# A change to a kernel

A Trainium2 kernel in raw Bass. Each change is traced through the code before it is run; then its result is given, and at the end why.

## The inputs

From the reference program:

~~~python
kernel_name = 'mk_xattn_seq_d2_seqx_r4_09ae41'
~~~

The reference program's inputs, by name, type and shape:

~~~text
x: float32 [2, 1024, 256]
ctx_1024: float32 [2, 77, 256]
L0_xattn_Wq1: float32 [256, 256]
L0_xattn_Wkv1: float32 [256, 512]
L0_xattn_Wo1: float32 [256, 256]
L0_xattn_bo1: float32 [256]
L0_xattn_Wq2: float32 [256, 256]
L0_xattn_Wkv2: float32 [256, 512]
L0_xattn_Wo2: float32 [256, 256]
L0_xattn_bo2: float32 [256]
L0_xattn_Wff1: float32 [256, 2048]
L0_xattn_bff1: float32 [2048]
L0_xattn_Wff2: float32 [1024, 256]
L0_xattn_bff2: float32 [256]
L0_xattn_ln1_s: float32 [256]
L0_xattn_ln1_b: float32 [256]
L0_xattn_ln2_s: float32 [256]
L0_xattn_ln2_b: float32 [256]
L0_xattn_ln3_s: float32 [256]
L0_xattn_ln3_b: float32 [256]
L1_xattn_Wq: float32 [256, 256]
L1_xattn_bq: float32 [256]
L1_xattn_Wk: float32 [256, 256]
L1_xattn_bk: float32 [256]
L1_xattn_Wv: float32 [256, 256]
L1_xattn_bv: float32 [256]
L1_xattn_Wfc: float32 [256, 256]
L1_xattn_bfc: float32 [256]
L1_xattn_norm_w: float32 [256]
~~~

## The kernel

This version passes the check below. Parts that the changes do not touch are left out, as marked.

~~~python
from contextlib import ExitStack
import numpy as np
import concourse.bass as bass
# ... lines 4 to 10 stand in the diff
AX = mybir.AxisListType
P = 128
B, S, D = 2, 1024, 256
T = B * S
NC = D // P
TILES = T // P
BLK = 512
BLOCKS = T // BLK
TPB = BLK // P
H, DH = 16, 16
HG = 4
GROUPS = B * H // HG
GPB = GROUPS // B
# ... lines 24 to 46 stand in the diff
N_COLS = 34
ROW_BO1, ROW_BO2, ROW_BFF2, ROW_W, ROW_BFC = range(5)
def build(nc, a):
    with ExitStack() as ctx:
        ends, sizes = {}, {}
        def sb(name, shape, dt=F32):
            t = ctx.enter_context(nc.sbuf_tensor(name, shape, dt))
            ends[name] = nc.sbuf_base
            sizes[name] = int(np.prod(shape[1:])) * mybir.dt.size(dt)
            return t
        def over(name, old, shape, dt, start=0):
            return nc.alloc_sbuf_tensor_at(name, shape, dt, offset=ends[old] - sizes[old] + start)
        def sem(name):
# ... lines 60 to 68 stand in the diff
        xT = sb("xT", [P, NC, T])
        wkv1, wo1 = sb("wkv1", [P, NC, 2 * D]), sb("wo1", [P, NC, D])
        wq2, wkv2, wo2 = sb("wq2", [P, NC, D]), sb("wkv2", [P, NC, 2 * D]), sb("wo2", [P, NC, D])
        wff1, wff2 = sb("wff1", [P, NC, 2 * F]), sb("wff2", [P, FC, D])
        early = sb("early", [P, 5 * NC * D + 4 * 2 * D])
        wql, wkT, wvT, wfcT, wq1 = (early[:, i * NC * D:(i + 1) * NC * D].rearrange("p (c n) -> p c n", c=NC) for i in range(5))
        vstage = early[:, 5 * NC * D:5 * NC * D + 8 * D].rearrange("p (t h d) -> p t h d", t=4, h=H)
# ... lines 76 to 97 stand in the diff
        wff1_lo = over("wff1_lo", "wff1", [P, NC, 2, FC, P], F32R)
        wff1_v = wff1[:, :, :].rearrange("p c (i f n) -> p c i f n", i=2, f=FC)
# ... lines 100 to 114 stand in the diff
        s1 = probs[:, :, :, :].rearrange("p a b c -> p (a b c)")[:, 0:BLOCKS * TPB * CTX].rearrange(
            "p (r t n) -> p r t n", r=BLOCKS, t=TPB)
        p1T = sb("p1T", [P, BLOCKS, BLK])
# ... lines 118 to 124 stand in the diff
        w_in = {n: sem(f"{n}_in") for n in ("cols", "rows", "wqkv1", "wo1", "w2", "wo2", "wff", "wl1", "ctx", "k2")}
        k_in = [sem(f"k_in{i}") for i in range(2)]
        q_in = [[sem(f"q_in{h}{i}") for i in range(2)] for h in range(2)]
        v_in = [sem(f"v_in{i}") for i in range(2)]
        m_in = [sem("m_in0"), sem("m_in1")]
        q2_in = [[sem(f"q2_in{h}{i}") for i in range(4)] for h in range(2)]
        m2_in = [sem(f"m2_in{i}") for i in range(4)]
        part_out = [sem(f"part_out{i}") for i in range(RING)]
        v_out = [sem(f"v_out{i}") for i in range(2)]
        y_out = sem("y_out")
        pool_step, c_bq = sem("pool_step"), sem("c_bq")
# ... lines 136 to 142 stand in the diff
            sem(n) for n in ("w1_hi", "w1_lo", "w2_split", "x_hi_done", "x_lo_done", "hid_hi_done", "hid_lo_done"))
        s_full, s_red = sem("s_full"), sem("s_red")
        st_full, exp_done = sem("st_full"), sem("exp_done")
        pv_done, out_copied, out_turned = sem("pv_done"), sem("out_copied"), sem("out_turned")
        m_step, m_turned, m_copied = (sem(n) for n in ("m_step", "m_turned", "m_copied"))
        rec_done, att_done = sem("rec_done"), sem("att_done")
        s2_full, s2_red = sem("s2_full"), sem("s2_red")
        y_full, y_added, bias_added = sem("y_full"), sem("y_added"), sem("bias_added")
# ... lines 151 to 156 stand in the diff
# ... lines 157 to 159 left out
            return (g[0], 1) if g[1] == 0 else (g[0] + 1, 0)
# ... lines 161 to 166 stand in the diff
        TURNS += [(X3, blk) for blk in range(BLOCKS)]
# ... lines 168 to 173 left out
        def proj_bank(u):
            return (4 if u < PROJ_2 else CHAIN) + u % 2
        def part(u):
            return (part_1 if u < PROJ_2 else part_2)[:, u % RING, :, 0:width(u)]
# ... lines 178 to 188 left out
        LINEAR, GATE, WIDE = 4, 5, (0, 1, 6, 7)
# ... lines 190 to 198 left out
        def st_bank(g, k, h):
            tail = isinstance(g[0], int) and g == (LAST_PAIR, 1) and k >= LEAD
            return (ST, ST + 1, 0, 1)[h] if tail else ST + h % 2
        EARLY = 2
        LEAD = 4
        PROJ = [(k, o, blk) for blk in range(2) for k in "qk" for o in range(NC)]
        PROJ_B0 = len(PROJ)
        PROJ += [("k2", o, 0) for o in range(NC)]
        PROJ_K2 = len(PROJ)
# ... lines 208 to 212 left out
        def first_of(blk):
            return TPB * blk if blk < 2 else PROJ_K2 + TPB * (blk - 2)
        def width(u):
            return B * CTX if PROJ[u][0] == "k2" else BLK
# ... lines 217 to 223 left out
        def _(eng):
# ... lines 225 to 237 left out
            eng.dma_start(wkv2[:, :, :], chunks(a["Wkv2"])).then_inc(w_in["w2"], 16)
            for t, n in ((wql, "Wq"), (wkT, "WkT"), (wvT, "WvT"), (wfcT, "WfcT")):
                eng.dma_start(t[:, :, :], chunks(a[n])).then_inc(w_in["wl1"], 16)
            eng.dma_start(rows[:, :, :], a["rows"].partition_broadcast(P)).then_inc(w_in["rows"], 16)
# ... lines 242 to 248 stand in the diff
                elif kind == "k":
                    dst = k_d[NC * (blk // 2) + o, :, :, BLK * (blk % 2):BLK * (blk % 2) + BLK]
                else:
                    dst = {"q": q_d, "q2": q2_d}[kind][blk % 2, NC * (blk // 2) + o]
                eng.dma_start(dst.rearrange("i r n -> r i n"), part(u)).then_inc(part_out[slot], 16)
            def store_v(t):
                eng.wait_ge(v_done, t + 2)
# ... lines 256 to 296 stand in the diff
                    for u in range(PROJ_B0, PROJ_K2):
                        store_parts(u)
                for i in range(TPB):
                    store_parts(first_of(blk) + i)
# ... lines 301 to 325 left out
            self_group((LAST_PAIR, 0), False)
# ... lines 327 to 337 stand in the diff
            parts_stored(eng, half)
            load_q2(0)
            load_q2(1)
            eng.wait_ge(st_full, 64 * GROUPS)
# ... lines 342 to 358 left out
            for blk in range(BLOCKS):
                if blk < BLOCKS - 1:
                    eng.wait_ge(l_out, TPB * (blk + 1))
                else:
# ... lines 363 to 369 stand in the diff
            def alone(ins):
# ... lines 371 to 387 stand in the diff
            alone(eng.memset(p1T[:, :, :], 0.0))
            assert done[0] == CONSTS
            eng.wait_ge(w_in["rows"], 16)
            for n, row in enumerate((ROW_BO1, ROW_BO2, ROW_BFF2)):
# ... lines 392 to 395 left out
                if n == 1:
                    eng.wait_ge(w_in["wff"], 32)
                    eng.wait_ge(pv_done, 16 * GROUPS)
                    for f in range(0, FC, 2):
# ... lines 400 to 402 left out
                        eng.tensor_tensor(wff2_lo[:, f:f + 2, :], w, hi.bitcast(F32), ALU.subtract).then_inc(w2_split, 1)
                        eng.wait_ge(w2_split, f + 2)
                if n == 0:
# ... lines 406 to 415 stand in the diff
                    eng.tensor_tensor(x[:, i, :], x[:, i, :], rows[:, ROW_W, :], ALU.mult).then_inc(l_out, 1)
        @block.tensor
        def _(eng):
# ... lines 419 to 467 left out
            def values(t):
                if t >= 2:
                    eng.wait_ge(v_done, t - 1)
                for c in range(NC):
                    mm_ = eng.matmul(ps[:, 6 + t % 2, 0:D], xT[:, c, P * t:P * t + P], wkv1[:, c, D:2 * D],
                                     start=(c == 0), stop=(c == NC - 1))
                mm_.then_inc(v_full, 1)
# ... lines 475 to 481 stand in the diff
                    eng.wait_ge(q_in[half][slot], 16 * RUNS * (g[0] + 1))
                for i in range(2):
# ... lines 484 to 492 stand in the diff
            eng.sem_inc(out_turned, EARLY)
            eng.wait_ge(pool_step, IDENTS_SET)
            turn(LN1, 0)
            eng.wait_ge(w_in["wqkv1"], 32)
# ... lines 497 to 537 left out
            for b in range(B):
                setup(CTX, D, [(ctxT[:, c, cut[b]], wkv2[:, c, D:2 * D]) for c in range(NC)])
            for w in (wkT, wvT):
                for o in range(NC):
# ... lines 542 to 549 stand in the diff
            setup(P, B * CTX, [(bq_wide[:, c, :], kT[:, c, :]) for c in range(NC)])
            eng.wait_ge(w_in["rows"], 16)
            for b in range(B):
# ... lines 553 to 585 left out
            def scores_t(g, k, h, first=False):
# ... lines 587 to 593 stand in the diff
                elif k > LEAD:
                    eng.wait_ge(exp_done, 64 * G + 4 * k + h - 3)
                elif h < 2:
# ... lines 597 to 604 stand in the diff
                eng.wait_ge(exp_done, 64 * G + 4 * k + 4)
                if k == 0:
                    eng.wait_ge(v_in[slot], 16 * (g[0] + 1))
# ... lines 608 to 613 left out
            def turn_out(e, half, m_before):
                eng.wait_ge(out_copied, e + 1)
                eng.wait_ge(m_copied, m_before)
                for t in range(TPB):
                    mm_ = eng.transpose(ps[:, MISC, P * t:P * t + P], outT[:, half, P * t:P * t + P], ident[:, :])
# ... lines 619 to 627 stand in the diff
                four = scores(lead_g, j) if lead or k < LEAD else iter(())
                for h, n in enumerate((3, 1, 0, 0)):
                    scores_t(g, k, h, first)
# ... lines 631 to 662 left out
            self_group((LAST_PAIR, 1), lead=False, chain=chain(0, 0))
# ... lines 664 to 687 stand in the diff
                eng.wait_ge(out_copied, 2 * GROUPS + 2 * G + half)
                for h in range(HG):
                    mm_ = eng.matmul(ps[32 * h:32 * h + 32, PV, :], v2[0:CTXP, b, G % GPB, 32 * h:32 * h + 32],
                                     probs[0:CTXP, half, h, :], start=True, stop=True)
                mm_.then_inc(pv_done, 1)
            def turn_out_2(G, half):
# ... lines 694 to 696 left out
                eng.wait_ge(m_copied, 2 * GROUPS + min(G + 2 + half, GROUPS))
                for t in range(TPB):
# ... lines 699 to 712 stand in the diff
                    weigh_2(G - 1, 1)
# ... lines 714 to 721 left out
# ... lines 722 to 728 stand in the diff
# ... lines 729 to 795 left out
            for n in range(FC * BLOCKS + FF_LAG):
                if n < FC * BLOCKS:
                    widen(n)
# ... lines 799 to 805 stand in the diff
# ... lines 806 to 825 left out
        def _(eng):
            def turn_copy(phase, blk):
                for c in range(NC):
# ... lines 829 to 834 left out
                    else:
                        i = COL_LN + 4 * (LN1, LN2, LN3).index(phase)
                        eng.activation(xT[:, c, BLK * blk:BLK * blk + BLK], src, ACT.Identity,
                                       scale=cols[:, i + c:i + c + 1], bias=cols[:, i + 2 + c:i + 3 + c]).then_inc(turn_done, 1)
            def high(u):
                n, slot = width(u), u % RING
# ... lines 841 to 850 stand in the diff
                    eng.wait_ge(v_out[t // 2 % 2], 16 * (t // 4))
                eng.activation(vstage[:, t % 4, :, 0:DH], ps[:, 6 + t % 2, 0:D].rearrange("p (h d) -> p h d", h=H),
                               ACT.Copy).then_inc(v_done, 1)
            eng.wait_ge(w_in["cols"], 16)
            turn_copy(LN1, 0)
            eng.wait_ge(pool_step, V_PADS_SET)
            for blk in range(BLOCKS):
                if blk == 2:
# ... lines 859 to 881 stand in the diff
                su[0] += 1
                eng.wait_ge(su_full, k + 1)
                src = view(ps[0:m, 6 + k % 2, 0:n])
# ... lines 885 to 901 left out
            def chain(n, b):
# ... lines 903 to 906 left out
# ... lines 907 to 927 stand in the diff
                for h in (2 * pr, 2 * pr + 1):
# ... lines 929 to 935 stand in the diff
                eng.activation(outT[:, half, :], ps[:, PV, :], ACT.Copy).then_inc(out_copied, 1)
            def step(g, k, lead=True, first=False):
# ... lines 938 to 967 left out
# ... lines 968 to 978 stand in the diff
                               ACT.Copy).then_inc(x_hi_done, 1)
# ... lines 980 to 993 stand in the diff
                eng.wait_ge(out_turned, EARLY + e - 1)
                eng.activation(outT[:, half, :], ps[:, PV, :], ACT.Copy).then_inc(out_copied, 1)
# ... lines 996 to 1089 left out
        def _(eng):
# ... lines 1091 to 1103 left out
            def root_steps(v, y, w, h, scale, e, ready=None):
# ... lines 1105 to 1109 left out
                for i in range(3):
# ... lines 1111 to 1114 left out
                    ins = eng.scalar_tensor_tensor(out=y, in0=w, scalar=1.5, in1=y, op0=ALU.add, op1=ALU.mult)
# ... lines 1116 to 1140 left out
                    pass
# ... lines 1142 to 1178 stand in the diff
# ... lines 1179 to 1186 left out
            for blk in range(2):
                eng.wait_ge(x_in[blk + 2], 16)
# ... lines 1189 to 1205 stand in the diff
                eng.tensor_scalar(bq_wide[:, c, :], ones[:, :], cols[:, COL_BQ + c:COL_BQ + c + 1], None,
                                  ALU.mult).then_inc(c_bq, 1)
# ... lines 1208 to 1215 left out
            for blk in range(2, BLOCKS):
                for i in range(TPB):
                    u = first_of(blk) + i
# ... lines 1219 to 1225 stand in the diff
                k = TILES * n + i
# ... lines 1227 to 1229 left out
            def chain(n, b):
# ... lines 1231 to 1250 left out
                u = PROJ_2 + 2 * NC * b
# ... lines 1252 to 1269 stand in the diff
                    reduce_(g, k + 16 - LEAD)
                elif lead:
# ... lines 1272 to 1314 left out
            def w1_low(f):
                lo, w, hi = (v[:, :, :, f, :] for v in (wff1_lo, wff1_v, wff1_hi))
                eng.wait_ge(w1_hi, f + 1)
                eng.tensor_tensor(lo, w, hi.bitcast(F32), ALU.subtract).then_inc(w1_lo, 1)
            def x_low(blk):
# ... lines 1320 to 1341 stand in the diff
                    attended_2(G - 1, 1)
# ... lines 1343 to 1349 stand in the diff
                for n in range(UNITS):
# ... lines 1351 to 1430 left out
def kernel(**inputs):
# ... lines 1432 to 1434 left out
    v = {k: np.asarray(t) for k, t in inputs.items()}
# ... lines 1436 to 1442 stand in the diff
        "x": v["x"],
        "ctxT": v["ctx_1024"].transpose(2, 0, 1).reshape(D, B * CTX),
# ... lines 1445 to 1463 left out
~~~

## The check

Each version is built for the chip and then run in the instruction-level simulator with its race detector on. The run must end, and the outputs must be finite and agree with the reference within bounds. A version can fail by a data race, a semaphore race, a deadlock, NaN or inf, wrong values, a read of memory that it has not written, or a refusal by the build. The simulator fills memory that was never written with NaN and refuses most reads of bytes that still belong to an earlier tile.

## Change 1, to the kernel above

~~~diff
--- before.py
+++ after.py
@@ -4,7 +4,6 @@
 from concourse import mybir
 F32 = mybir.dt.float32
 F32R = mybir.dt.float32r
-BF16 = mybir.dt.bfloat16
 I32 = mybir.dt.int32
 ACT = mybir.ActivationFunctionType
 ALU = mybir.AluOpType
@@ -24,23 +23,26 @@
 KC = S // P
 CTX = 77
 CTXP = 96
+CTXE = CTX + 1
 F = 4 * D
 FC = F // P
-PARTS = 3
-RING = 5
+TILE_ROWS, HT = 64, 2
+HP = HG // HT
+PARTS = 2
+RING = 4
 HID_RING = 4
 FF_LAG = 3
-ROWS = 6 * DH
+ROWS = 3 * DH
 MROW = ROWS
 KROWS = ROWS + PARTS
 SCALE = 64 ** -0.5
 L1_SCALE = 1.0 / 16.0
 LN_EPS = 1e-5
 RMS_EPS = 1e-8
-Q_PART = (0, 0, 0, 1, 1, 2)
-K_PART = (0, 1, 2, 0, 1, 0)
-PAIRS = len(Q_PART)
-RUNS = PARTS
+Q_RUNS = ((0, 2), (2, 1))
+K_RUNS = ((0, 1), (1, 2))
+RUNS = HT * len(Q_RUNS)
+HEADS = (0, 2, 1, 3)
 COL_LN = 0
 COL_FF = 12
 COL_BQ, COL_BK, COL_BV = 28, 30, 32
@@ -60,9 +62,9 @@
             return ctx.enter_context(nc.semaphore(name))
         def scratch(name, shape, dt):
             return nc.dram_tensor(name, shape, dt).ap()
-        q_d, q2_d = (scratch(n, [2, B * NC, PARTS, P, BLK], BF16) for n in ("q_parts", "q2_parts"))
-        k_d = scratch("k_parts", [B * NC, PARTS, P, S], BF16)
-        k2_d = scratch("k2_parts", [NC, PARTS, P, B * CTX], BF16)
+        q_d, q2_d = (scratch(n, [2, B * NC, PARTS, P, BLK], F32) for n in ("q_parts", "q2_parts"))
+        k_d = scratch("k_parts", [B * NC, PARTS, P, S], F32)
+        k2_d = scratch("k2_parts", [NC, PARTS, P, B * CTX], F32)
         v_d = scratch("v_groups", [P, KC, GROUPS * P], F32)
         x = sb("x", [P, TILES, D])
         tok = sb("tok", [P, TILES, D])
@@ -76,22 +78,22 @@
         ctxT = sb("ctxT", [P, NC, B * CTX])
         cols = sb("cols", [P, N_COLS])
         rows = sb("rows", [P, 5, D])
-        ident, identb = sb("ident", [P, P]), sb("identb", [P, P], BF16)
+        ident = sb("ident", [P, P])
         ones = sb("ones", [P, P])
         bq_wide = sb("bq_wide", [P, NC, P])
-        stack = sb("stack", [P, 4, HG, S], BF16)
-        qs = stack[:, :, :, :].rearrange("p s h n -> p s (h n)").rearrange("p s (f h n) -> p s f h n", f=2, h=HG)
-        k2 = sb("k2", [P, B, H, CTXP], BF16)
+        stack = sb("stack", [P, 4, HP, S], F32R)
+        qs = stack[:, :, :, :].rearrange("p s h n -> p s (h n)").rearrange("p s (f h n) -> p s f h n", f=2, h=HP)
+        k2 = sb("k2", [P, B, GPB, HP, CTXP], F32R)
         v1 = sb("v1", [P, 2, KC, P])
         attT = (wkv1, wkv2)
         v2 = sb("v2", [P, B, GPB, P])
         rest = sb("rest", [P, 2, BLK])
         probs = sb("probs", [P, 2, HG, BLK])
         def ring(v):
-            return v.bitcast(BF16)[:, 0:RING * PARTS * BLK].rearrange("p (s i n) -> p s i n", s=RING, i=PARTS)
+            return v[:, 0:RING * PARTS * BLK].rearrange("p (s i n) -> p s i n", s=RING, i=PARTS)
         part_1, part_2 = ring(probs[:, :, :, :].rearrange("p a b c -> p (a b c)")), ring(early[:, :])
         outT = sb("outT", [P, 2, BLK])
-        half_stack = 2 * HG * S * mybir.dt.size(BF16)
+        half_stack = 2 * HP * S * mybir.dt.size(F32R)
         hid_hi = over("hid_hi", "stack", [P, HID_RING, BLK], F32R)
         hid_lo = over("hid_lo", "stack", [P, HID_RING, BLK], F32R, half_stack // 2)
         wff1_hi = over("wff1_hi", "stack", [P, NC, 2, FC, P], F32R, half_stack)
@@ -100,15 +102,14 @@
         wff2_hi, wff2_lo = over("wff2_hi", "v1", [P, FC, D], F32R), over("wff2_lo", "wff2", [P, FC, D], F32R)
         x_hi = [over(f"x_hi{i}", t, [P, NC, BLK], F32R) for i, t in enumerate(("rest", "outT"))]
         x_lo = over("x_lo", "xT", [P, NC, T], F32R)
-        hid = k2[:, :, :, :].rearrange("p b h n -> p (b h n)").bitcast(F32)[:, 0:2 * BLK].rearrange("p (r n) -> p r n", r=2)
+        hid = over("hid", "k2", [P, 2, BLK], F32)
         gate = vstage[:, 0:2, :, :].rearrange("p a h d -> p a (h d)")
         st = sb("st", [P, TPB, 6])
         mv = sb("mv", [P, 2, TPB, 2])
         var, half_var, rstd = (sb(n, [P, 2, TPB]) for n in ("var", "half_var", "rstd"))
         mm = sb("mm", [P, 2, 32])
-        mrest = sb("mrest", [P, 2, 32])
-        mpart = sb("mpart", [P, 2, PARTS * 32], BF16)
-        mT = sb("mT", [P, 2, P], BF16)
+        mpart = sb("mpart", [P, 2, 96])
+        mT = sb("mT", [P, 2, P])
         rec = sb("rec", [P, 2, TPB * HG])
         kT, vT, g1, cb = (sb(n, [P, NC, B * CTX]) for n in ("kT", "vT", "g1", "cb"))
         vw = sb("vw", [P, B, D])
@@ -118,7 +119,6 @@
         m1, nm1, sum1, r1, ss1, rms, ms, half_ms = (sb(n, [P, BLOCKS, TPB]) for n in ("m1", "nm1", "sum1", "r1", "ss1", "rms", "ms", "half_ms"))
         sq = sb("sq", [P, D])
         ps = ctx.enter_context(nc.psum_tensor("ps", [P, 8, BLK], F32))
-        ps_b = ps[:, 7, :].bitcast(BF16)
         ST, PV, MISC = 4, 6, 7
         CHAIN = 2
         x_in = [sem(f"x_in{i}") for i in range(BLOCKS)]
@@ -136,7 +136,7 @@
         dve_step = sem("dve_step")
         var_ready, tok_ready = sem("var_ready"), sem("tok_ready")
         turn_full, turn_done = sem("turn_full"), sem("turn_done")
-        pj_full, hi_done, rest_done, mid_done, lo_done = (sem(n) for n in ("pj_full", "hi_done", "rest_done", "mid_done", "lo_done"))
+        pj_full, hi_done, rest_done = (sem(n) for n in ("pj_full", "hi_done", "rest_done"))
         v_full, v_done = sem("v_full"), sem("v_done")
         su_full, su_done = sem("su_full"), sem("su_done")
         w1_hi, w1_lo, w2_split, x_hi_done, x_lo_done, hid_hi_done, hid_lo_done = (
@@ -151,6 +151,7 @@
         ff_gate, ff_full, narrowed, gate_done, hid_done = sem("ff_gate"), sem("ff_full"), sem("narrowed"), sem("gate_done"), sem("hid_done")
         l_full, l_added, l_max, l_exp, l_turned, l_pT, l_pv, l_y, l_sq, l_root, l_scaled, l_out, l_last = (
             sem(f"l_{n}") for n in ("full", "added", "max", "exp", "turned", "pT", "pv", "y", "sq", "root", "scaled", "out", "last"))
+        IDENTS_SET, V_PADS_SET, STACK_SET, CONSTS = 2, 4, 8, 15
         block = ctx.enter_context(nc.Block())
         LN1, ATT1, LN2, ATT2, LN3, X3 = range(6)
         LAST_PAIR = GROUPS // 2 - 1
@@ -161,6 +162,10 @@
         Q2_SLOT = (0, 2, 1, 3)
         def q2_slot(G, half):
             return qs[:, Q2_SLOT[G % 4], half, :, :]
+        def rows_of(tile, n):
+            return slice(TILE_ROWS * tile, TILE_ROWS * tile + n)
+        def max_rows(tile):
+            return slice(TILE_ROWS * tile + MROW, TILE_ROWS * tile + KROWS)
         TURNS = [(LN1, blk) for blk in range(BLOCKS)]
         TURNS += [(phase, 2 * b + i) for att, ln in ((ATT1, LN2), (ATT2, LN3)) for b in range(B)
                   for phase in (att, ln) for i in range(2)]
@@ -242,7 +247,7 @@
             eng.dma_start(wo1[:, :, :], chunks(a["Wo1"])).then_inc(w_in["wo1"], 16)
             def store_parts(u):
                 kind, o, blk = PROJ[u]
-                eng.wait_ge(lo_done, u + 1)
+                eng.wait_ge(rest_done, u + 1)
                 slot = u % RING
                 if kind == "k2":
                     dst = k2_d[o]
@@ -256,41 +261,38 @@
                 b, kc, pair = t // KC, t % KC, t // 2 % 2
                 eng.dma_start(v_d[:, kc:kc + 2, GPB * P * b:GPB * P * b + GPB * P],
                               vstage[:, 2 * pair:2 * pair + 2, :, :].rearrange("p t h d -> p t (h d)")).then_inc(v_out[pair], 16)
-            def load_stack(dst, src, heads, which, done):
-                i = 0
-                while i < PAIRS:
-                    rise = int(i + 1 < PAIRS and which[i + 1] > which[i])
-                    n = 1
-                    while i + n < PAIRS and which[i + n] == which[i] + rise * n:
-                        n += 1
-                    rows = src[which[i]:which[i] + (n if rise else 1)].rearrange("i (r h) n -> (i r) h n", r=DH)
-                    rows = rows[:, heads, :].rearrange("r h n -> r (h n)")
-                    if not rise:
-                        rows = rows.unsqueeze(0).to_broadcast([n, DH, rows.shape[-1]])
-                    eng.dma_start(dst[DH * i:DH * (i + n), :, :].rearrange("r h n -> r (h n)"), rows).then_inc(done, 16)
-                    i += n
+            def load_stack(dst, src, gg, runs, done):
+                for tile in range(HT):
+                    at = HT * HP * tile + HP * gg
+                    for i, n in runs:
+                        rows = src[0:n].rearrange("i (r h) n -> (i r) h n", r=DH)[:, at:at + HP, :]
+                        row = TILE_ROWS * tile + DH * i
+                        eng.dma_start(dst[row:row + DH * n, :, :].bitcast(F32).rearrange("r h n -> r (h n)"),
+                                      rows.rearrange("r h n -> r (h n)")).then_inc(done, 16)
             def load_group(g):
                 pair, slot = g
                 def of(d):
                     return d[bass.ds(pair, 1)].rearrange("o i p n -> (o i) p n")
-                heads = slice(HG * slot, HG * slot + HG)
-                load_stack(stack[:, 2 + slot, :, :], of(k_d), heads, K_PART, k_in[slot])
+                load_stack(stack[:, 2 + slot, :, :], of(k_d), slot, K_RUNS, k_in[slot])
                 for h in range(2):
-                    load_stack(qs[:, slot, h, :, :], of(q_d[h]), heads, Q_PART, q_in[h][slot])
+                    load_stack(qs[:, slot, h, :, :], of(q_d[h]), slot, Q_RUNS, q_in[h][slot])
             def load_v(g):
                 G, slot = num(g), g[1]
                 eng.dma_start(v1[:, slot, :, :], v_d[:, :, bass.ds(P * G, P)]).then_inc(v_in[slot], 16)
             def load_max(g, half):
                 G, slot = num(g), g[1]
                 eng.wait_ge(m_copied, 2 * G + half + 1)
-                eng.dma_start(qs[MROW:KROWS, slot, half, :, :].rearrange("i h n -> i (h n)"),
-                              mT[0:PARTS * HG * TPB, half, :]).then_inc(m_in[half], 16)
+                n = PARTS * HP * TPB
+                for tile in range(HT):
+                    eng.dma_start(qs[max_rows(tile), slot, half, :, :].bitcast(F32).rearrange("i h n -> i (h n)"),
+                                  mT[n * tile:n * tile + n, half, :]).then_inc(m_in[half], 16)
             def v_stored(tiles):
                 for s in range(2):
                     eng.wait_ge(v_out[s], 16 * tiles // 4)
             for blk in range(BLOCKS):
                 if blk == 2:
                     parts_stored(eng, PROJ_B0)
+                    eng.wait_ge(pool_step, STACK_SET)
                     load_group((0, 0))
                     v_stored(KC)
                     load_v((0, 0))
@@ -327,11 +329,13 @@
             self_group((LAST_PAIR, 1), None)
             def load_q2(G, halves=(0, 1)):
                 for h in halves:
-                    load_stack(q2_slot(G, h), q2_d[h, G // 2], slice(HG * (G % 2), HG * (G % 2) + HG), Q_PART, q2_in[h][G % 4])
+                    load_stack(q2_slot(G, h), q2_d[h, G // 2], G % 2, Q_RUNS, q2_in[h][G % 4])
             def load_max_2(G):
                 eng.wait_ge(m_copied, 2 * GROUPS + G + 1)
-                eng.dma_start(stack[MROW:KROWS, Q2_SLOT[G % 4], :, :].rearrange("i h n -> i (h n)"),
-                              mT[0:PARTS * HG * KC, G % 2, :]).then_inc(m2_in[G % 4], 16)
+                n = PARTS * HP * KC
+                for tile in range(HT):
+                    eng.dma_start(stack[max_rows(tile), Q2_SLOT[G % 4], :, :].bitcast(F32).rearrange("i h n -> i (h n)"),
+                                  mT[n * tile:n * tile + n, G % 2, :]).then_inc(m2_in[G % 4], 16)
             half = PROJ_2 + 2 * NC
             for u in range(PROJ_2, half):
                 store_parts(u)
@@ -363,7 +367,6 @@
                     eng.wait_ge(l_last, TPB)
                 eng.dma_start(out_v[:, TPB * blk:TPB * blk + TPB, :], x[:, TPB * blk:TPB * blk + TPB, :]).then_inc(y_out, 16)
             eng.wait_ge(y_out, 16 * BLOCKS)
-        IDENTS_SET, V_PADS_SET, CONSTS = 4, 6, 15
         @block.gpsimd
         def _(eng):
             done = [0]
@@ -371,17 +374,19 @@
                 done[0] += 1
                 ins.then_inc(pool_step, 1)
                 eng.wait_ge(pool_step, done[0])
-            for t in (ident, identb):
-                alone(eng.memset(t[:, :], 0.0))
-                alone(eng.affine_select(out=t[:, :], in_=t[:, :], compare_op=ALU.not_equal, fill=1.0, base=0,
-                                        pattern=[[-1, P]], channel_multiplier=1))
+            alone(eng.memset(ident[:, :], 0.0))
+            alone(eng.affine_select(out=ident[:, :], in_=ident[:, :], compare_op=ALU.not_equal, fill=1.0, base=0,
+                                    pattern=[[-1, P]], channel_multiplier=1))
             alone(eng.memset(vstage[:, :, :, :], 0.0))
             alone(eng.memset(vstage[:, :, :, DH:DH + 1], 1.0))
             alone(eng.memset(ones[:, :], 1.0))
             alone(eng.memset(mpart[:, :, :], 0.0))
-            alone(eng.memset(stack[MROW:MROW + PARTS, 2:4, :, :], 1.0))
-            alone(eng.memset(k2[:, :, :, :], 0.0))
-            alone(eng.memset(k2[MROW:MROW + PARTS, :, :, 0:CTX], 1.0))
+            upper = [slice(TILE_ROWS * tile + 32, TILE_ROWS * tile + 64) for tile in range(HT)]
+            for half in upper:
+                alone(eng.memset(stack[half, 2:4, :, :].bitcast(F32), 1.0))
+            alone(eng.memset(k2[:, :, :, :, :].bitcast(F32), 0.0))
+            for half in upper:
+                alone(eng.memset(k2[half, :, :, :, 0:CTX].bitcast(F32), 1.0))
             alone(eng.memset(v2[:, :, :, :], 0.0))
             alone(eng.memset(v2[0:CTX, :, :, :].rearrange("p b g (h d) -> p (b g) h d", h=HG)[:, :, :, DH:DH + 1], 1.0))
             alone(eng.memset(vw[:, :, :], 0.0))
@@ -406,10 +411,13 @@
                     parts_stored(eng, PROJ_K2)
                     for b in range(B):
                         for o in range(NC):
-                            for i, p, n in ((0, 0, 3), (3, 0, 2), (5, 0, 1)):
-                                eng.dma_start(k2[DH * i:DH * (i + n), b, 8 * o:8 * o + 8, 0:CTX],
-                                              k2_d[o, p:p + n, :, CTX * b:CTX * b + CTX].rearrange("i (r h) n -> (i r) h n", r=DH)
-                                              ).then_inc(w_in["k2"], 16)
+                            for tile in range(HT):
+                                for i, m in K_RUNS:
+                                    row, at = TILE_ROWS * tile + DH * i, HT * HP * tile
+                                    eng.dma_start(k2[row:row + DH * m, b, 2 * o:2 * o + 2, :, 0:CTX].bitcast(F32).rearrange("r g q n -> r (g q) n"),
+                                                  k2_d[o, 0:m, :, CTX * b:CTX * b + CTX].rearrange(
+                                                      "i (r h) n -> (i r) h n", r=DH)[:, at:at + HT * HP, :]
+                                                  ).then_inc(w_in["k2"], 16)
             for blk in range(BLOCKS - 1):
                 for i in range(TPB * blk, TPB * blk + TPB):
                     eng.wait_ge(l_scaled, i + 1)
@@ -475,7 +483,7 @@
             def scores(g, j, first=False):
                 G, slot = num(g), g[1]
                 half, jj = divmod(j, 8)
-                h, t0 = jj // 2, 2 * (jj % 2)
+                q, t = divmod(jj, TPB)
                 if j == 0:
                     eng.wait_ge(k_in[slot], 16 * RUNS * (g[0] + 1))
                 if j in (0, 8):
@@ -484,9 +492,10 @@
                     n = 32 * G + 2 * j + i
                     if not (first and n < 2):
                         eng.wait_ge(s_red, n - 1)
+                    rows_i = rows_of(1 - i, ROWS)
                     for kh in range(2):
-                        mm_ = eng.matmul(ps[:, 2 * i + kh, :], qs[0:ROWS, slot, half, h, P * (t0 + i):P * (t0 + i) + P],
-                                         stack[0:ROWS, 2 + slot, h, BLK * kh:BLK * kh + BLK], start=True, stop=True)
+                        mm_ = eng.matmul(ps[:, 2 * i + kh, :], qs[rows_i, slot, half, q, P * t:P * t + P],
+                                         stack[rows_i, 2 + slot, q, BLK * kh:BLK * kh + BLK], start=True, stop=True)
                         if kh == 1:
                             mm_.then_inc(s_full, 1)
                         yield
@@ -542,8 +551,8 @@
                     setup(P, B * CTX, [(w[:, c, P * o:P * o + P], ctxT[:, c, :]) for c in range(NC)])
             eng.wait_ge(su_done, SETUP_1)
             eng.wait_ge(pool_step, CONSTS)
-            eng.wait_ge(m_step, 4)
-            eng.transpose(ps_b[0:96, 0:P], mpart[:, 0, :], identb[:, :]).then_inc(m_turned, 1)
+            eng.wait_ge(m_step, 2)
+            eng.transpose(ps[0:96, MISC, 0:P], mpart[:, 0, :], ident[:, :]).then_inc(m_turned, 1)
             eng.wait_ge(c_bq, NC)
             for o in range(NC):
                 setup(P, B * CTX, [(wql[:, c, P * o:P * o + P], kT[:, c, :]) for c in range(NC)])
@@ -587,7 +596,7 @@
                 G, slot = num(g), g[1]
                 half, kc = divmod(k, KC)
                 if kc == 0 and h == 0:
-                    eng.wait_ge(m_in[half], 16 * (G + 1))
+                    eng.wait_ge(m_in[half], 16 * HT * (G + 1))
                 if st_bank(g, k, 2) == ST:
                     if not (first and k == 0 and h < 2):
                         eng.wait_ge(exp_done, 64 * G + 4 * k + h - 1)
@@ -597,8 +606,9 @@
                     eng.wait_ge(exp_done, 64 * G + 4 * k + h - 1)
                 else:
                     eng.wait_ge(s_red, 32 * GROUPS)
-                eng.matmul(ps[:, st_bank(g, k, h), :], stack[0:KROWS, 2 + slot, h, P * kc:P * kc + P],
-                           qs[0:KROWS, slot, half, h, :], start=True, stop=True).then_inc(st_full, 1)
+                tile, q = divmod(HEADS[h], HP)
+                eng.matmul(ps[:, st_bank(g, k, h), :], stack[rows_of(tile, KROWS), 2 + slot, q, P * kc:P * kc + P],
+                           qs[rows_of(tile, KROWS), slot, half, q, :], start=True, stop=True).then_inc(st_full, 1)
             def weigh(g, k):
                 G, slot = num(g), g[1]
                 half, kc = divmod(k, KC)
@@ -619,9 +629,9 @@
                 mm_.then_inc(out_turned, 1)
             def turn_max(g, half):
                 e = 2 * num(g) + half
-                eng.wait_ge(m_step, 4 * e + 4)
+                eng.wait_ge(m_step, 2 * e + 2)
                 eng.wait_ge(att_done, EARLY + e - 1)
-                eng.transpose(ps_b[0:96, 0:P], mpart[:, half, :], identb[:, :]).then_inc(m_turned, 1)
+                eng.transpose(ps[0:96, MISC, 0:P], mpart[:, half, :], ident[:, :]).then_inc(m_turned, 1)
             def step(g, k, lead=True, first=False):
                 G = num(g)
                 lead_g, j = (g, k + 16 - LEAD) if k < LEAD else (after(g), k - LEAD)
@@ -664,24 +674,29 @@
             weigh((LAST_PAIR, 1), 15)
             eng.wait_ge(att_done, EARLY + 2 * GROUPS - 1)
             turn_out(2 * GROUPS - 1, 1, 2 * GROUPS)
-            def scores_2(G, t):
+            def scores_2(G, m):
                 b, slot = G // GPB, Q2_SLOT[G % 4]
-                if t % TPB == 0:
-                    eng.wait_ge(q2_in[t // TPB][G % 4], 16 * RUNS * (G // 4 + 1))
-                n = KC * G + t
-                if n >= 2:
-                    eng.wait_ge(s2_red, n - 1)
-                for h in range(HG):
-                    mm_ = eng.matmul(ps[:, n % 2, CTX * h:CTX * h + CTX], qs[0:ROWS, slot, t // TPB, h, P * (t % TPB):P * (t % TPB) + P],
-                                     k2[0:ROWS, b, HG * (G % GPB) + h, 0:CTX], start=True, stop=True)
+                half, t0 = divmod(2 * m, TPB)
+                if t0 == 0:
+                    eng.wait_ge(q2_in[half][G % 4], 16 * RUNS * (G // 4 + 1))
+                n = KC // 2 * G + m
+                if n >= 1:
+                    eng.wait_ge(s2_red, n)
+                for q in range(HP):
+                    for t in (t0, t0 + 1):
+                        c = CTXE * (2 * q + t - t0)
+                        for tile in range(HT):
+                            mm_ = eng.matmul(ps[:, tile, c:c + CTXE], qs[rows_of(tile, ROWS), slot, half, q, P * t:P * t + P],
+                                             k2[rows_of(tile, ROWS), b, G % GPB, q, 0:CTXE], start=True, stop=True)
                 mm_.then_inc(s2_full, 1)
             def scores_t2(G, n):
                 b, (half, h) = G // GPB, divmod(n, HG)
                 if n == 0:
-                    eng.wait_ge(m2_in[G % 4], 16 * (G // 4 + 1))
+                    eng.wait_ge(m2_in[G % 4], 16 * HT * (G // 4 + 1))
                 eng.wait_ge(exp_done, 64 * GROUPS + UNITS * G + n - 1)
-                eng.matmul(ps[0:CTXP, ST + h % 2, :], k2[0:KROWS, b, HG * (G % GPB) + h, :],
-                           qs[0:KROWS, Q2_SLOT[G % 4], half, h, :], start=True, stop=True).then_inc(st_full, 1)
+                tile, q = divmod(HEADS[h], HP)
+                eng.matmul(ps[0:CTXP, ST + h % 2, :], k2[rows_of(tile, KROWS), b, G % GPB, q, :],
+                           qs[rows_of(tile, KROWS), Q2_SLOT[G % 4], half, q, :], start=True, stop=True).then_inc(st_full, 1)
             def weigh_2(G, half):
                 b = G // GPB
                 eng.wait_ge(exp_done, 64 * GROUPS + UNITS * G + 4 * half + 4)
@@ -699,14 +714,14 @@
                     mm_ = eng.transpose(ps[:, MISC, P * t:P * t + P], outT[:, half, P * t:P * t + P], ident[:, :])
                 mm_.then_inc(out_turned, 1)
             def turn_max_2(G):
-                eng.wait_ge(m_step, 8 * GROUPS + 4 * G + 4)
+                eng.wait_ge(m_step, 4 * GROUPS + 2 * G + 2)
                 eng.wait_ge(att_done, EARLY + 2 * GROUPS + max(2 * G - 3, 0))
-                eng.transpose(ps_b[0:96, 0:P], mpart[:, G % 2, :], identb[:, :]).then_inc(m_turned, 1)
+                eng.transpose(ps[0:96, MISC, 0:P], mpart[:, G % 2, :], ident[:, :]).then_inc(m_turned, 1)
             def cross_unit(G, n):
                 if G < GROUPS:
                     scores_t2(G, n)
-                if G + 2 < GROUPS:
-                    scores_2(G + 2, n)
+                if G + 2 < GROUPS and n % 2 == 0:
+                    scores_2(G + 2, n // 2)
                 if n == 0 and G >= 1:
                     turn_out_2(G - 1, 0)
                 if n == 1 and G >= 1:
@@ -722,7 +737,8 @@
             eng.wait_ge(w_in["k2"], 16 * RUNS * B * NC)
             for n, count in enumerate(FIRST_S2):
                 G, t = divmod(n, KC)
-                scores_2(G, t)
+                if t % 2 == 0:
+                    scores_2(G, t // 2)
                 if (G, t) == (1, 3):
                     turn_max_2(0)
                 advance(after_self, count)
@@ -799,7 +815,7 @@
                 if n < FC:
                     advance(after_cross, FF_PIECES[n])
                 if n == FF_LAG:
-                    eng.wait_ge(s2_red, KC * GROUPS)
+                    eng.wait_ge(s2_red, KC // 2 * GROUPS)
                     eng.wait_ge(out_copied, 4 * GROUPS)
                     eng.wait_ge(att_done, EARLY + 4 * GROUPS)
                 if n >= FF_LAG:
@@ -841,10 +857,7 @@
                 eng.wait_ge(pj_full, u + 1)
                 if u >= RING:
                     eng.wait_ge(part_out[slot], 16 * (u // RING))
-                eng.activation(part(u)[:, 0, :], ps[:, proj_bank(u), 0:n], ACT.Copy).then_inc(hi_done, 1)
-            def middle(u):
-                eng.wait_ge(rest_done, u + 1)
-                eng.activation(part(u)[:, 1, :], rest[:, u % 2, 0:width(u)], ACT.Copy).then_inc(mid_done, 1)
+                eng.activation(part(u)[:, 0, :].bitcast(F32R), ps[:, proj_bank(u), 0:n], ACT.Copy).then_inc(hi_done, 1)
             def values(t):
                 eng.wait_ge(v_full, t + 1)
                 if t >= 4 and t % 2 == 0:
@@ -859,23 +872,15 @@
                     turn_copy(LN1, BLOCKS - 1)
                     for u in range(PROJ_B0, PROJ_K2):
                         high(u)
-                    for u in range(PROJ_B0, PROJ_K2):
-                        middle(u)
                 for i in range(TPB):
                     u = first_of(blk) + i
                     high(u)
-                    if blk < 2 and i > 0:
-                        middle(u - 1)
                     values(TPB * blk + i)
-                    if blk >= 2:
-                        middle(u)
                     if blk < 2 and i == 1:
                         turn_copy(LN1, blk + 1)
-                if blk < 2:
-                    middle(first_of(blk) + TPB - 1)
             def max_copy(e, half):
                 eng.wait_ge(m_turned, e + 1)
-                eng.activation(mT[0:96, half, :], ps_b[0:96, 0:P], ACT.Copy).then_inc(m_copied, 1)
+                eng.activation(mT[0:PARTS * HG * TPB, half, :], ps[0:PARTS * HG * TPB, MISC, 0:P], ACT.Copy).then_inc(m_copied, 1)
             su = [0]
             def setup_done(dst, m, n, bias=None, view=lambda v: v):
                 k = su[0]
@@ -907,21 +912,15 @@
                 for _ in range(KC):
                     yield
                 u = PROJ_2 + 2 * NC * b
-                first = u
                 for blk in (2 * b, 2 * b + 1):
                     turn_copy(ln, blk)
-                    if u > first and n == 0:
-                        middle(u - 1)
                     yield
                     if n == 0:
                         for o in range(NC):
                             high(u)
-                            if o > 0:
-                                middle(u - 1)
                             u += 1
                             yield
                 if n == 0:
-                    middle(u - 1)
                     yield
             def exps(g, k, pr, first=False):
                 G = num(g)
@@ -929,7 +928,7 @@
                     eng.wait_ge(st_full, 64 * G + 4 * k + h + 1)
                     if h == 0 and not (first and k < 2):
                         eng.wait_ge(pv_done, 16 * G + k - 1)
-                    eng.activation(probs[:, k % 2, h, :], ps[:, st_bank(g, k, h), :], ACT.Exp, scale=SCALE).then_inc(exp_done, 1)
+                    eng.activation(probs[:, k % 2, HEADS[h], :], ps[:, st_bank(g, k, h), :], ACT.Exp, scale=SCALE).then_inc(exp_done, 1)
             def out_copy(e, half):
                 eng.wait_ge(pv_done, 8 * e + 8)
                 eng.wait_ge(out_turned, EARLY + e - 1)
@@ -968,11 +967,9 @@
             def w1_high(f):
                 eng.activation(wff1_hi[:, :, :, f, :], wff1_v[:, :, :, f, :], ACT.Copy).then_inc(w1_hi, 1)
             def x_high(blk):
-                if blk == 0:
-                    eng.wait_ge(lo_done, len(PROJ))
-                elif blk == 1:
+                if blk == 1:
                     eng.wait_ge(out_turned, EARLY + 4 * GROUPS)
-                else:
+                elif blk > 1:
                     eng.wait_ge(ff_full, FC * (blk - 1))
                 eng.wait_ge(turn_done, 2 * TURNS.index((LN3, blk)) + 2)
                 eng.activation(x_hi[blk % 2][:, :, :], xT[:, :, BLK * blk:BLK * blk + BLK],
@@ -980,14 +977,14 @@
             def max_copy_2(G):
                 eng.wait_ge(m_turned, 2 * GROUPS + G + 1)
                 if G >= 2:
-                    eng.wait_ge(m2_in[(G - 2) % 4], 16 * ((G - 2) // 4 + 1))
-                eng.activation(mT[0:96, G % 2, :], ps_b[0:96, 0:P], ACT.Copy).then_inc(m_copied, 1)
+                    eng.wait_ge(m2_in[(G - 2) % 4], 16 * HT * ((G - 2) // 4 + 1))
+                eng.activation(mT[0:PARTS * HG * KC, G % 2, :], ps[0:PARTS * HG * KC, MISC, 0:P], ACT.Copy).then_inc(m_copied, 1)
             def exp_2(G, n):
                 half, h = divmod(n, HG)
                 eng.wait_ge(st_full, 64 * GROUPS + UNITS * G + n + 1)
                 if h == 0:
                     eng.wait_ge(pv_done, 16 * GROUPS + max(2 * G + half - 1, 0))
-                eng.activation(probs[0:CTXP, half, h, :], ps[0:CTXP, ST + h % 2, :], ACT.Exp, scale=SCALE).then_inc(exp_done, 1)
+                eng.activation(probs[0:CTXP, half, HEADS[h], :], ps[0:CTXP, ST + h % 2, :], ACT.Exp, scale=SCALE).then_inc(exp_done, 1)
             def out_copy_2(G, half):
                 e = 2 * GROUPS + 2 * G + half
                 eng.wait_ge(pv_done, 16 * GROUPS + 2 * G + half + 1)
@@ -1142,37 +1139,24 @@
             def remainder(u):
                 n = width(u)
                 eng.wait_ge(hi_done, u + 1)
-                if u >= 2:
-                    eng.wait_ge(mid_done, u - 1)
-                    eng.wait_ge(lo_done, u - 1)
-                eng.tensor_tensor(rest[:, u % 2, 0:n], ps[:, proj_bank(u), 0:n], part(u)[:, 0, :],
+                eng.tensor_tensor(part(u)[:, 1, :].bitcast(F32R), ps[:, proj_bank(u), 0:n], part(u)[:, 0, :],
                                   ALU.subtract).then_inc(rest_done, 1)
-            def low(u):
-                n = width(u)
-                eng.wait_ge(mid_done, u + 1)
-                eng.wait_ge(rest_done, u + 1)
-                eng.tensor_tensor(part(u)[:, 2, :], rest[:, u % 2, 0:n], part(u)[:, 1, :],
-                                  ALU.subtract).then_inc(lo_done, 1)
             def reduce_tile(g, j, i):
                 G = num(g)
                 half, jj = divmod(j, 8)
-                h, t0 = jj // 2, 2 * (jj % 2)
                 eng.wait_ge(s_full, 32 * G + 2 * j + i + 1)
-                k = 4 * h + t0 + i
+                k = HP * TPB * (1 - i) + jj
                 eng.tensor_reduce(mm[:, half, k:k + 1], ps[:, 2 * i:2 * i + 2, :], AX.XY, ALU.max).then_inc(s_red, 1)
             def reduce_(g, j):
                 for i in range(2):
                     reduce_tile(g, j, i)
             def split_max(e, s, n):
-                p = mpart[:, s, 0:PARTS * n].rearrange("p (i n) -> p i n", i=PARTS)
-                eng.tensor_scalar(p[:, 0, :], mm[:, s, 0:n], -1.0, None, ALU.mult).then_inc(m_step, 1)
-                eng.wait_ge(m_step, 4 * e + 1)
-                eng.scalar_tensor_tensor(out=mrest[:, s, 0:n], in0=mm[:, s, 0:n], scalar=-1.0, in1=p[:, 0, :],
+                hi, lo = (mpart[:, s, 0:PARTS * n].rearrange("p (t i n) -> p t i n", t=HT, i=PARTS)[:, :, i, :] for i in range(PARTS))
+                m = mm[:, s, 0:n].rearrange("p (t n) -> p t n", t=HT)
+                eng.tensor_scalar(hi.bitcast(F32R), m, -1.0, None, ALU.mult).then_inc(m_step, 1)
+                eng.wait_ge(m_step, 2 * e + 1)
+                eng.scalar_tensor_tensor(out=lo.bitcast(F32R), in0=m, scalar=-1.0, in1=hi,
                                          op0=ALU.mult, op1=ALU.subtract).then_inc(m_step, 1)
-                eng.wait_ge(m_step, 4 * e + 2)
-                eng.tensor_copy(p[:, 1, :], mrest[:, s, 0:n]).then_inc(m_step, 1)
-                eng.wait_ge(m_step, 4 * e + 3)
-                eng.tensor_tensor(p[:, 2, :], mrest[:, s, 0:n], p[:, 1, :], ALU.subtract).then_inc(m_step, 1)
             def maxima(g, half):
                 G = num(g)
                 e = 2 * G + half
@@ -1189,17 +1173,13 @@
                 for i in range(TPB):
                     u = first_of(blk) + i
                     remainder(u)
-                    if i > 0:
-                        low(u - 1)
                     if i < 2:
                         stats(0, blk + 2, 2 * i)
                         stats(0, blk + 2, 2 * i + 1)
                     if i == 2:
                         norm(0, blk + 2)
-                low(u)
             for u in range(PROJ_B0, PROJ_K2):
                 remainder(u)
-                low(u)
             eng.wait_ge(pool_step, CONSTS)
             eng.wait_ge(w_in["cols"], 16)
             for c in range(NC):
@@ -1219,7 +1199,6 @@
                     remainder(u)
                     if TPB * (blk - 2) + i >= FIRST_PAIR:
                         next(first_tiles)
-                    low(u)
                     if TPB * (blk - 2) + i >= FIRST_PAIR:
                         next(first_tiles)
             def add(n, i):
@@ -1252,18 +1231,13 @@
                 for i in range(2):
                     if i > 0:
                         finish_norm()
-                        if n == 0:
-                            low(u - 1)
                     yield
                     if n == 0:
                         for o in range(NC):
                             remainder(u)
-                            if o > 0:
-                                low(u - 1)
                             u += 1
                             yield
                 if n == 0:
-                    low(u - 1)
                     yield
             def step(g, k, lead=True, first=False):
                 if k < LEAD:
@@ -1320,22 +1294,23 @@
                 cut = slice(BLK * blk, BLK * blk + BLK)
                 eng.wait_ge(x_hi_done, blk + 1)
                 eng.tensor_tensor(x_lo[:, :, cut], xT[:, :, cut], x_hi[blk % 2][:, :, :].bitcast(F32), ALU.subtract).then_inc(x_lo_done, 1)
-            def reduce_2(G, t):
-                n = KC * G + t
+            def reduce_2(G, m):
+                n = KC // 2 * G + m
                 eng.wait_ge(s2_full, n + 1)
-                dst = mm[:, G % 2, :].rearrange("p (f h t) -> p f h t", f=2, h=HG)[:, t // TPB, :, t % TPB]
-                eng.tensor_reduce(dst, ps[:, n % 2, 0:HG * CTX].rearrange("p (h n) -> p h n", h=HG),
+                half, t0 = divmod(2 * m, TPB)
+                dst = mm[:, G % 2, :].rearrange("p (a f q t) -> p a f q t", a=HT, f=2, q=HP)[:, :, half, :, t0:t0 + 2]
+                eng.tensor_reduce(dst, ps[:, 0:HT, 0:HG * CTXE].rearrange("p a (q t n) -> p a q t n", q=HP, t=2)[:, :, :, :, 0:CTX],
                                   AX.X, ALU.max).then_inc(s2_red, 1)
                 tick()
-                if t == KC - 1:
-                    eng.wait_ge(s2_red, KC * (G + 1))
+                if m == KC // 2 - 1:
+                    eng.wait_ge(s2_red, KC // 2 * (G + 1))
                     split_max(2 * GROUPS + G, G % 2, 32)
             def attended_2(G, half):
                 attended((GROUPS // 2 + G // 2, G % 2), half)
                 tick()
             def cross_unit(G, n):
-                if G + 2 < GROUPS:
-                    reduce_2(G + 2, n)
+                if G + 2 < GROUPS and n % 2 == 0:
+                    reduce_2(G + 2, n // 2)
                 if n == 1 and G >= 1:
                     attended_2(G - 1, 0)
                 if n == 5 and G >= 1:
@@ -1343,7 +1318,8 @@
             after_self = chain(0, 1)
             advance(after_self, AHEAD)
             for n, count in enumerate(FIRST_S2):
-                reduce_2(*divmod(n, KC))
+                if n % 2 == 0:
+                    reduce_2(*divmod(n // 2, KC // 2))
                 advance(after_self, count)
             after_cross = chain(1, 0)
             for G in range(GROUPS):
@@ -1436,7 +1412,7 @@
     l0 = {k[len("L0_xattn_"):]: t for k, t in v.items() if k.startswith("L0_xattn_")}
     l1 = {k[len("L1_xattn_"):]: t for k, t in v.items() if k.startswith("L1_xattn_")}
     def by_feature(w):
-        return w.reshape(D, NC, P // DH, DH).transpose(0, 1, 3, 2).reshape(D, D)
+        return w.reshape(D, NC, 2, HT, HP, DH).transpose(0, 1, 5, 3, 2, 4).reshape(D, D)
     def columns(t):
         return t.reshape(-1, P).T
     arrays = {
~~~

### Trace

1. Hunks in order.
- Constants: BF16 goes; PARTS 2, RING 4, ROWS 48, KROWS 50, two row tiles of 64 partitions, Q_RUNS/K_RUNS, RUNS 4, HEADS, CTXE 78.
- Scratch DRAM becomes F32; stack and k2 become F32R with half the head axis; identb, mrest and ps_b go; mpart and mT are F32; hid uses over().
- mid_done and lo_done go; the pool_step constants move and change; rows_of and max_rows are new.
- Sync: store_parts, load_stack, load_group, load_max, load_q2, load_max_2, and a STACK_SET wait.
- Pool: memsets and k2 loads.
- PE: scores, scores_t, both max turns, scores_2 (now banks 0 and 1 by tile), scores_t2, cross_unit, and the FF wait.
- ACT: high writes F32R, middle goes, max copies, HEADS in the exps, x_high loses a wait.
- DVE: remainder writes part 1, low goes, reduce_tile, split_max, reduce_2. Host: by_feature.

2. Sizes. stack was 4*4*1024*2 = 32768 B and is 4*2*1024*4 = 32768 B. half_stack stays 16384, so the hid and wff1_hi overlays keep their offsets. k2 is 2*4*2*96*4 = 6144 B, as before, and hid needs 4096. The ring is 4*2*512 = 4096 floats, exactly probs. early has 4608 floats, so part_2 fits. Net growth is 384+512-256-256 = 384 B, which is small.

3. Pool count: ident 2 (IDENTS_SET), vstage 4 (V_PADS_SET), ones 5, mpart 6, stack halves 8 (STACK_SET), k2 zero 9, k2 halves 11, v2 13, vw 14, p1T 15. `assert done[0] == CONSTS` holds. The inner `row` in the k2 loads reuses the outer loop's name, but this block ends the n == 0 trip and the next trip rebinds it.

4. Does the memset of partitions 32-63 collide with the loads of rows 32-47? load_group follows `eng.wait_ge(pool_step, STACK_SET)` on the sync queue. The k2 loads follow `alone` waits on Pool. Rows 48-49 then hold 1.0 in both tiles, and no run writes them: Q_RUNS and K_RUNS end at row 16*3 = 48. The memsets start at partitions 32 and 96 and span 32 each.

5. Split algebra. Q blocks: parts 0,1 then 0. K blocks: part 0, then 0,1. The products are hi*hi, lo*hi and hi*lo. No broadcast is needed. Each load makes 2 tiles * 2 runs = 4 DMAs = 64 counts, equal to 16*RUNS. k2: B*NC*2*2 = 16 DMAs = 256, equal to 16*4*4.

6. Head order. by_feature orders a chunk as (dh, tile, group, q), so feature head index is 4*tile+2*gg+q. load_stack slices `at = 4*tile + 2*gg`, two heads. The k2 load slices four heads at 4*tile as (g q) into groups 2o, 2o+1. HEADS = (0,2,1,3) gives tile/q (0,0),(1,0),(0,1),(1,1), and exps write `probs[:, k % 2, HEADS[h], :]`, natural order for weigh, which waits for all four. This agrees.

7. Ring of 4. PROJ: 8, then k2 to 10, then PROJ_2 = 18, total 26. high(4) waits part_out[0] >= 16. high(12) waits 48, that is stores 0, 4, 8. Can store 8 wait on something behind high(12)? It needs remainder(8), the group loads and v_stored(KC); those values come from blk 0 and 1, earlier on ACT. Middle trip high(18): slot 2, 64, stores 2, 6, 10, 14. chain(0,0) makes 18-21 without needing each other's stores; 22 needs store 18, issued by the `range(PROJ_2, half)` loop after the self groups. No cycle.

8. Removed waits. remainder(u) writes part 1 after hi_done u+1, and high had waited for the slot's store, so reuse is ordered through ACT. The stores wait rest_done u+1, and DVE is the final reader of the projection bank. x_high(0) loses lo_done: its buffer lies over rest, which none of the printed new lines writes, so the protected access has gone. DVE reads PSUM as one input and SBUF as the other, which is legal.

9. Self scores. i = 0 uses tile 1 into banks 0,1; i = 1 uses tile 0 into banks 2,3. The Trainium skill's PSUM page warns that different row tiles must not write one bank at once; here banks differ. scores_t: h 0,2 are tile 0 in bank 4, h 1,3 tile 1 in bank 5; in the tail, tile 0 takes bank 0 and tile 1 bank 1, after s_red 32*GROUPS. reduce_tile writes k = 8*(1-i)+jj, with jj = 4q+t.

10. Maxima. For n = 16, split_max lays out (tile, part, 8), 32 columns. mT rows 16*tile+8*i+4q+t go to max_rows as 2 rows of (q, 512): 16*128 = 2*1024. Cross: 32 rows per tile = 2*2048, with inner order (half, q, t) matching mm's (a f q t). Columns 64-95 of mpart were zeroed, so the 96-column transpose reads written bytes. m_step is 2 per e: 2e+2, and 4*GROUPS+2G+2 in cross. m_in counts 2 DMAs, so 16*HT*(G+1); the m2_in waits match. The next load into the same semaphore follows a later transpose, past the earlier wait on PE.

11. Does a later reduction overwrite mm before split_max's second read? The same slot is written only after the next split waits `m_step, 2 * e + 1`, whose count covers both earlier steps. It closes.

12. Cross scores. n = 4G+m. scores_2 waits s2_red >= n, so all earlier reductions are done before banks 0,1 are rewritten. n = 0 follows weigh(.., 15), which waited for every self exponential, so the tail reads are over. Tile 0 writes bank 0, tile 1 bank 1, at c = 0, 78, 156, 234; the end is 312 of 512. Starts clear bits, not data, and nothing accumulates. Column 77 of k2 is zeroed and the reduction takes 0:77.

13. Cycle with the single buffer? PE issues scores_2(m) at unit 2m and needs reduce m-1, which DVE has at unit 2m-2, before that unit's chain pieces. First trip: no wait; at (1,3), turn_max_2(0) needs reductions 0-3, already fed. Last: n = 31 waits 31, and FF waits KC//2*GROUPS = 32, which is reached.

14. Operand form. reduce_2 reads tile, q, t, n beside the partition: four free dims, within the 4-D layout of the SBUF page, and its q and t steps (156, 78) even merge. The output has 2*2*2. Matmuls start at partition 0 or 64 with 48 or 50 rows, both operands F32R, outputs 78, 128-partition or 96-partition. F32 transposes write the F32 bank 7.

15. F32R provenance: high, remainder and split_max write through `bitcast(F32R)`, then DMAs move the bytes as F32. A DMA into F32R would be a cast, and the DMA page allows casts only from GpSimd, so the bitcast avoids it. Whether the builder wants the last writer itself to be F32R is not settled by the printed lines. The memsets are 0 and 1, exact at any rounding.

16. No fault was found. The riskiest new access is scores_2 rewriting banks 0 and 1 without double buffering; `eng.wait_ge(s2_red, n)` closes it. Residual doubt lies in omitted waits before probs is reused, in the builder's view of F32R, and in two-part precision. The forecast is a pass.

Verdict before the run: it passes the check (chance of passing: 77 in 100).

### Result

The version passed the check.

## Why change 1 passed

A near version failed with a data race:

~~~text
RaceCondition: Single-core race (core 0)
WRITE(stack) without proper synchronization with prior op WRITE(stack) which is Pool instruction #12, but this WRITE is only synchronized with Pool instructions through #9. The current op is SDMA packets on HWDGE queue of SP (qSPDynamicHW) engines 0,1,2,3,4,5,6,7,8,9,10,11,12,13,14,15 (#29 on engine 0).
Prior Instruction I-462 :  PL Memset wait:S[pool_step]>=6 out=[dt.float32@stack_set+266240:[[8192, 32], [1, 4096]]] mode=Const constant=1065353216  update:S[pool_step]++1
[cut]
~~~

From that version to this one:

~~~diff
--- before.py
+++ after.py
@@ -152,4 +152,5 @@
         l_full, l_added, l_max, l_exp, l_turned, l_pT, l_pv, l_y, l_sq, l_root, l_scaled, l_out, l_last = (
             sem(f"l_{n}") for n in ("full", "added", "max", "exp", "turned", "pT", "pv", "y", "sq", "root", "scaled", "out", "last"))
+        IDENTS_SET, V_PADS_SET, STACK_SET, CONSTS = 2, 4, 8, 15
         block = ctx.enter_context(nc.Block())
         LN1, ATT1, LN2, ATT2, LN3, X3 = range(6)
@@ -292,4 +293,5 @@
                 if blk == 2:
                     parts_stored(eng, PROJ_B0)
+                    eng.wait_ge(pool_step, STACK_SET)
                     load_group((0, 0))
                     v_stored(KC)
@@ -366,5 +368,4 @@
                 eng.dma_start(out_v[:, TPB * blk:TPB * blk + TPB, :], x[:, TPB * blk:TPB * blk + TPB, :]).then_inc(y_out, 16)
             eng.wait_ge(y_out, 16 * BLOCKS)
-        IDENTS_SET, V_PADS_SET, CONSTS = 2, 4, 15
         @block.gpsimd
         def _(eng):
~~~

The place most easily broken is the ones memset on `stack`. Two Pool memsets now fill partitions 32-63 and 96-127 of `stack[half, 2:4, :, :]`, and the SP loads then write rows 32-47 of each tile. In the kernel before the change the Pool memset covered only `stack[MROW:MROW + PARTS, 2:4, :, :]`, with `MROW = ROWS` = 96, while the stacked loads ended at row 96. The two writers were disjoint, so no wait was needed. With `ROWS = 3 * DH` the loads end inside the memset's partitions.

`eng.wait_ge(pool_step, STACK_SET)` before `load_group((0, 0))` orders them. `alone` raises `pool_step` once per instruction, and the second half's memset makes it 8 = `STACK_SET`.

The near version lacks that wait. Its message names the pair: an SP-queue DMA write of `stack` against a Pool Memset, `[8192, 32]`, constant 1065353216 (1.0), that waits `pool_step>=6` and so is the first half's memset, the seventh step. The rule comes from the message: the checker wants the DMA's write synchronized with the earlier Pool write. Moving the constants above the blocks puts the name in place before the SP block's body uses it.

The trace in hindsight. The forecast was right. Step 4 decided it: it asked whether the memset meets the loads and closed on the line that the near version lacks; step 3's count of 8 supports it. Step 12 holds too: nothing accumulates in those columns, and the column end 312 is 4*78. The pass settles, for simulator and build only, step 15's doubt about F32R provenance and step 16's about precision and reuse of `probs`. Steps 7, 8 and 12 rest partly on left-out lines: the chain pieces, the other users of `rest`, and the tail of the self groups. Nothing here was run on a chip.

To carry over. When a memset is widened to whole 32-partition blocks and a DMA later fills part of them, check that the DMA's queue waits for the count reached after the last of those memsets.
